# A change to a kernel

A Trainium2 kernel in raw Bass. Each change is traced through the code before it is run; then its result is given, and at the end why.

## The inputs

The reference program's inputs, by name, type and shape:

~~~text
x: float32 [1250, 768]
src: int32 [20000]
dst: int32 [20000]
L0_gnn_norm_g: float32 [768]
L0_gnn_norm_b: float32 [768]
L0_gnn_W1: float32 [768, 768]
L0_gnn_a_src1: float32 [4, 192]
L0_gnn_a_dst1: float32 [4, 192]
L0_gnn_b1: float32 [768]
L0_gnn_W2: float32 [768, 192]
L0_gnn_a_src2: float32 [2, 96]
L0_gnn_a_dst2: float32 [2, 96]
L0_gnn_b2: float32 [192]
L0_gnn_Wu: float32 [960, 768]
L0_gnn_bu: float32 [768]
L0_mix_w_qkv: float32 [768, 2304]
L0_mix_w_proj: float32 [768, 768]
L0_mix_b_proj: float32 [768]
L0_ffn_router_w: float32 [768, 8]
L0_ffn_w_gate: float32 [8, 768, 768]
L0_ffn_w_up: float32 [8, 768, 768]
L0_ffn_w_down: float32 [8, 768, 768]
L0_ffn_ws_gate: float32 [768, 384]
L0_ffn_ws_up: float32 [768, 384]
L0_ffn_ws_down: float32 [384, 768]
L0_ffn_sg_w: float32 [768, 1]
L0_ffn_sg_b: float32 [1]
~~~

## The kernel

This version passes the check below. Parts that the changes do not touch are left out, as marked.

~~~python
from contextlib import ExitStack
import concourse.bass as bass
from concourse import mybir
F32 = mybir.dt.float32
BF16 = mybir.dt.bfloat16
F16 = mybir.dt.float16
I32 = mybir.dt.int32
U32 = mybir.dt.uint32
U16 = mybir.dt.uint16
ALU = mybir.AluOpType
ACT = mybir.ActivationFunctionType
AX = mybir.AxisListType
P = 128
# ... lines 14 to 16 left out
ARENA = 52900
# ... lines 18 to 20 left out
        self.eng, self.sem, self.n = eng, sem, 0
# ... lines 22 to 25 left out
    def wait(self, but=0):
        if self.n > but:
            self.eng.wait_ge(self.sem, self.n - but)
def gps_layer(nc, x, src, dst, norm_g, norm_b, W1, a_src1, a_dst1, b1, W2, a_src2, a_dst2, b2, Wu, bu,
              w_qkv, w_proj, b_proj, router_w, w_gate, w_up, w_down, ws_gate, ws_up, ws_down, sg_w, sg_b,
              out):
    N, D = x.shape
# ... lines 33 to 50 left out
    NTM = -(-((2 * N + NE * (HP - 1)) // HP) // 2)
    assert T * NT == N and T * EC == E and T <= P and G <= 512 and NTM % 2 == 1
    assert C1 == 2 * C2 and H1 * C1 == D and NCH == 186
    with ExitStack() as ctx:
        def sem(name):
            return ctx.enter_context(nc.semaphore(name))
        arena = ctx.enter_context(nc.sbuf_tensor("arena", [P, ARENA], F32))
        ps = [ctx.enter_context(nc.psum_tensor(f"bank{i}", [P, 512], F32)) for i in range(8)]
# ... lines 59 to 71 left out
        ident = small(P)
# ... lines 73 to 214 left out
        NF = NT * D // FW
# ... lines 216 to 241 left out
        xgb = take(2 * D).rearrange("p (b n) -> p b n", b=2)
        xgT = take(2 * D).rearrange("p (b k n) -> p b k n", b=2, k=KD)
        EWW = KD * D
        EW = [(SMALL + WBO + i * EWW, SMALL + w) for i, w in enumerate((0, EWW, V12 + NT * D + KD * N + KD * HG - EWW))]
# ... lines 246 to 252 left out
        hh = take(2 * D).rearrange("p (b n) -> p b n", b=2)
        hT = take(2 * D).rearrange("p (b k n) -> p b k n", b=2, k=KD)
# ... lines 255 to 304 left out
        same = hh[:, 1, 0:P]
        block = ctx.enter_context(nc.Block())
        tp, dv, sc, pl = nc.tensor, nc.vector, nc.scalar, nc.gpsimd
        rowsplit = [(0, T // 5 * 5 - 5), (T - 5, 5)]
        def rows_dma(q, to, frm, s):
            for a, n in rowsplit:
                q.dma_start(to[a:a + n], frm[a:a + n]).then_inc(s, 16)
# ... lines 312 to 390 left out
        s_rowout = sem("rows_out")
        s_srow = [sem(f"score_row_in{b}") for b in range(2)]
        s_ab = sem("dst_rows_in")
        s_u = sem("head_u")
        s_t = sem("head_t")
        s_e = sem("head_exp")
        s_pt = sem("head_p")
        s_ptused = sem("head_p_used")
        s_hout = sem("head_out")
        s_o2p = sem("out2T_psum")
        s_o2 = sem("out2T_copied")
        s_o2ones = sem("out2T_ones")
        s_wub = sem("wub_in")
        s_fin = sem("gnn_psum")
        s_fin_taken = sem("gnn_taken")
        s_dve = sem("dve_step")
        s_pool = sem("pool_step")
        ROWSETS = [("s", 0, H1)] + [("ab", H1 + H2 + 2 * n, 2) for n in range(H1)] + [("s", H1, H2)] \
            + [("ab", H1 + H2 + 2 * n, 2) for n in range(H1, H1 + H2)]
        AB = [1, 2, 3, 4, 6, 7]
        S2 = 5
        PIECES = [(0, 4), (4, 4), (8, 2)]
        def side_mask(st):
            return 1 if 2 <= st < NT - 1 else 0
        SIDE_START1 = (0, 0, 11, 9)
        def side_layer1(h, st):
            return ((0, 1, 1, 1, 1, 1, 1, 1, 1, 0), (2, 1, 1, 1, 0, 0, 0, 0, 0, 0),
                    (2, 1, 1, 1, 1, 0, 0, 0, 0, 0), (2, 0, 0, 0, 0, 0, 0, 0, 0, 0))[h][st]
        SIDE_START2 = (3, 7, 8, 9)
        def side_layer2(h, st):
            return ((0, 1, 1, 1, 0, 0, 0, 0, 0, 0), (0,) * 10)[h][st]
        SIDE_END = 2
        AHEAD = 6
        def maxima(n, st):
            return ((0, 1, 2, 1, 2, 1, 1, 2, 1, 1), (1, 1, 1, 1, 1, 0, 1, 0, 0, 0), (1, 2, 1, 1, 1, 0, 0, 0, 0, 0),
                    (0,) * 10, (0, 1, 1, 1, 1, 0, 0, 0, 0, 0), (0,) * 10)[n][st]
        def rows_place(n):
            first = 0 if n < H1 else H1
            done = NT + AHEAD
            for m in range(first, n):
                for st in range(NT):
                    done += maxima(m, st)
                    if done >= (n - first + 1) * NT:
                        return m, st
            raise AssertionError(n)
        CHUNKS = [1, 2, 3, 0, 0, 1, 2, 3]
        NB = NF
        def mix_bank(t):
            return 6 if t == NT - 1 else 2
        def side_bank(u):
            n = sum(side_mask(st) for st in range(NT))
            return 6 + u % 2 if u < n else 5 + (u - n + 2) % 3
        assert sum(side_mask(s) for s in range(NT)) + sum(SIDE_START1) + sum(SIDE_START2) + SIDE_END + sum(
            side_layer1(h, s) for h in range(H1) for s in range(NT)) + sum(side_layer2(h, s) for h in range(H2) for s in range(NT)) == 2 * NF
        s_ws = sem("shared_weights_in")
        s_wsu = sem("shared_up_in")
        s_sgb = sem("sg_bias_in")
        s_xf = sem("xf_ready")
        s_lg = sem("logits_copied")
        s_picked = sem("picked")
        s_epre = sem("slot_psum")
        s_et = sem("expert_changes")
        s_sloti = sem("row_slots")
        s_rows = sem("rows_scattered")
        s_exin = sem("softmax_in")
        s_exout = sem("softmax_exp")
        s_sgp = sem("shared_gate_psum")
        s_sup = sem("shared_up_psum")
        s_ssil = sem("shared_silu")
        s_sh = sem("shared_h")
        s_shT = sem("shared_hT_psum")
        s_shTs = sem("shared_hT_sb")
        s_sdn = sem("shared_down_psum")
        s_sout = sem("shared_added")
        s_ew = [sem(f"expert_w{i}_in") for i in range(3)]
        s_xg = [sem(f"slot_rows_in{b}") for b in range(2)]
# ... lines 467 to 479 stand in the diff
        s_padout = sem("slot_info_padded")
        s_tokid = sem("token_ids")
        s_gate = sem("gates_ready")
        s_info = sem("slot_info_scattered")
        s_infoin = sem("slot_info_in")
        s_accz = sem("acc_cleared")
        s_accin = sem("out_rows_in")
        s_accout = sem("out_rows_added")
        def over_tiles(eng, tile):
            tile(0, 0)
            tile(1, 1)
            with eng.Fori(1, NTM // 2 - 1) as i:
                tile(2 * i, 0)
                tile(2 * i + 1, 1)
            for j in range(NTM - 3, NTM):
                tile(j, j % 2)
        def first_two(j):
            return isinstance(j, int) and j < 2
        def use(j, b):
            return (j - b) // 2 + 1 if isinstance(j, int) else None
        def wait_use(eng, s, j, b, each, ago=0):
            if isinstance(j, int):
                eng.wait_ge(s, each * ((j - b) // 2 + 1 - ago))
            else:
                eng.wait_ge(s, (j - b) * (each // 2) + each * (1 - ago))
        def ffn_sync(sp):
            sp.wait_ge(s_ptused, NT * (H1 + H2))
            sp.wait_ge(s_fe, 2 * NF)
            sp.dma_start(wsg[:, :, HS:HS + NE], router_w.rearrange("(k p) n -> p k n", p=P)).then_inc(s_ws, 16)
            sp.dma_start(wsg[:, :, HS + NE:HG], sg_w.rearrange("(k p) n -> p k n", p=P),
                         allow_slow_non_contiguous=True).then_inc(s_ws, 16)
            sp.dma_start(wsg[:, :, 0:HS], ws_gate.rearrange("(k p) n -> p k n", p=P)).then_inc(s_ws, 16)
            sp.dma_start(wsd[:, :, :], ws_down.rearrange("(k p) n -> p k n", p=P)).then_inc(s_ws, 16)
            sp.wait_ge(s_zero, 16 * (NTM + 1))
            sp.dma_start(sgb[0:T], sg_b.partition_broadcast(T)).then_inc(s_sgb, 16)
            sp.wait_ge(s_fin, 2 * NT)
            sp.dma_start(wsu, ws_up.rearrange("(k p) n -> p k n", p=P)).then_inc(s_wsu, 16)
            def load_expert(b, i):
                w = (w_gate, w_up, w_down)[i]
                sp.dma_start(ew[b][i], w[(NE - 1) * b].rearrange("(k p) n -> p k n", p=P)).then_inc(s_ew[i], 16)
            load_expert(0, 0)
            load_expert(0, 1)
            def store_rows(t):
                sp.wait_ge(s_sout, 2 * (t + 1))
                rows_dma(sp, out_rows[:, t].rearrange("p (c n) -> p c n", n=FW), x2[0:T, t], s_fout)
            for t in range(2):
                store_rows(t)
            sp.wait_ge(s_rows, 16 * 2 * NT)
            load_expert(1, 0)
            for t in range(2, 4):
                store_rows(t)
            sp.wait_ge(s_sup, NT)
            load_expert(1, 1)
            load_expert(1, 2)
            sp.wait_ge(s_sh, NT)
            load_expert(0, 2)
            for t in range(4, NT):
                store_rows(t)
            sp.wait_ge(s_info, 16 * 2 * NT)
            sp.wait_ge(s_padout, 16)
            sp.dma_start(slot_info[0:HP], info_dram.rearrange("(j h p) c -> p j h c", h=2, p=HP)).then_inc(s_infoin, 16)
            sp.dma_start(info_last, info_dram[(NTM - 1) * P:NTM * P]).then_inc(s_infoin, 16)
            sp.wait_ge(s_et, 2)
            sp.wait_ge(s_fout, 32 * NT)
            for c in range(NB1):
                at_step = sp.value_load(change_i[0:1, 0, c:c + 1], min_val=0, max_val=NTM)
                e = sp.value_load(change_i[0:1, 1, c:c + 1], min_val=0, max_val=NE - 1)
                to = [sp.value_load(change_i[0:1, 2 + i, c:c + 1], min_val=0, max_val=ARENA - EWW) for i in range(3)]
                for i, (w, done, each) in enumerate(((w_gate, s_g, 2), (w_up, s_up, 2), (w_down, s_y, 1))):
                    sp.wait_ge(s_ew[i], 16 * (c + 2))
                    if i == 2:
                        sp.wait_ge(s_ew[0], 16 * (c + 3))
                    sp.wait_ge(done, at_step * each + 1)
                    sp.dma_start(arena[:, bass.ds(to[i], EWW)].rearrange("p (k n) -> p k n", k=KD),
                                 w[bass.ds(e, 1)].rearrange("e (k p) n -> p (e k) n", p=P)).then_inc(s_ew[i], 16)
            for i in range(3):
# ... lines 556 to 598 left out
            pl.indirect_dma_start(out[:, :], ids, accb[:, 0], None, bounds_check=N - 1, oob_is_err=False).then_inc(s_accout, 16)
            pool.wait_ge(s_accout, 16 * (2 * NTM - 1))
        def ffn_pe(pe, xf_turn):
            pe.wait_ge(s_ws, 64)
            def shared_gate(t):
                pe.wait_ge(s_xta, XA + t + 1)
                pe.wait_ge(s_xtd, t + 1)
                if t >= 2:
                    pe.wait_ge(s_lg, t - 1)
                for k in range(KD):
                    ins = tp.matmul(ps[t % 2][0:T, 0:HG], xfT[:, k, t * T:(t + 1) * T], wsg[:, k, :],
                                    start=(k == 0), stop=(k == KD - 1))
                ins.then_inc(s_sgp, 1)
            def shared_up(t):
                if t >= 2:
                    pe.wait_ge(s_sh, t - 1)
                elif t == 0:
                    pe.wait_ge(s_wsu, 16)
                for k in range(KD):
                    ins = tp.matmul(ps[2 + t % 2][0:T, 0:HS], xfT[:, k, t * T:(t + 1) * T], wsu[:, k, :],
                                    start=(k == 0), stop=(k == KD - 1))
                ins.then_inc(s_sup, 1)
            def shared_turn(t):
                pe.wait_ge(s_sh, t + 1)
                if t >= 2:
                    pe.wait_ge(s_shTs, t - 1)
                for k in range(KS):
                    ins = tp.transpose(ps[4 + t % 2][:, k * T:(k + 1) * T], sg_h[0:T, t % 2, k * P:(k + 1) * P], ident[0:T, 0:T])
                ins.then_inc(s_shT, 1)
            def shared_down(t):
                pe.wait_ge(s_shTs, t + 1)
                for hf in range(2):
                    if t >= 1:
                        pe.wait_ge(s_sout, 2 * (t - 1) + hf + 1)
                    for k in range(KS):
                        ins = tp.matmul(ps[6 + hf][0:T, 0:384], sg_hT[:, t % 2, k, :], wsd[:, k, hf * 384:(hf + 1) * 384],
                                        start=(k == 0), stop=(k == KS - 1))
                    ins.then_inc(s_sdn, 1)
            for t in range(NT):
                if t + 3 < NT:
                    xf_turn(t + 3)
                shared_gate(t)
            shared_up(0)
            pe.wait_ge(s_picked, 1)
            for t in range(NT):
                ins = tp.matmul(ps[6][0:NE, 0:1], picked[0:T, t, :], ones_b[0:T, 0:1], start=(t == 0), stop=(t == NT - 1))
            ins.then_inc(s_cnt, 1)
            shared_up(1)
            pe.wait_ge(s_chunks, 2)
            tp.matmul(ps[6][0:T, 8:9 + NE], ech_b[0:NE, 0:1].to_broadcast([NE, T]), tri[0:NE, 0:NE + 1],
                      start=True, stop=True).then_inc(s_starts, 1)
            pe.wait_ge(s_startrow, 3)
            o = ps[5][0:T, 0:NT * NE].rearrange("p (t e) -> p t e", t=NT)
            tp.matmul(o, tri[0:T, 0:T], picked[0:T], start=True, stop=False)
            for t in range(NT - 1):
                n = NT - 1 - t
                tp.matmul(o[:, t + 1:NT], ones_b[0:T, 0:T], picked[0:T, t:t + 1].to_broadcast([T, n, NE]),
                          start=False, stop=False)
            tp.matmul(o, ones_b[0:1, 0:T], estart[0:1, 0:NE].unsqueeze(1).to_broadcast([1, NT, NE]),
                      start=False, stop=True).then_inc(s_epre, 1)
            shared_up(2)
            shared_turn(0)
            pe.wait_ge(s_sloti, 1)
            for t in range(3, NT):
                shared_up(t)
                shared_turn(t - 2)
                shared_down(t - 3)
            for t in range(NT, NT + 3):
                if t - 2 < NT:
                    shared_turn(t - 2)
                shared_down(t - 3)
            pe.wait_ge(s_sout, 2 * NT)
            def x_transposes(j, b):
                wait_use(pe, s_xg[b], j, b, 16)
                for i in range(2):
                    for k in range(3):
                        ins = tp.transpose(ps[6 + i][:, k * P:(k + 1) * P], xgb[:, b, (3 * i + k) * P:(3 * i + k + 1) * P], ident)
# ... lines 676 to 686 stand in the diff
                                    ew[h][i][:, k, n * 384:(n + 1) * 384], start=(k == 0), stop=(k == KD - 1))
                return ins
            def tile(j, b):
                loads = pe.value_load(loads_i[0:1, bass.ds(j, 1)], min_val=32, max_val=16 * (NB1 + 2))
                pe.wait_ge(s_xTs, 2 * j + 2)
                for m in range(2):
                    pe.wait_ge(s_ew[m], loads)
                    for i in range(2):
# ... lines 695 to 715 stand in the diff
            pe.wait_ge(s_et, 2)
            x_transposes(0, 0)
            over_tiles(pe, tile)
            pe.wait_ge(s_last, 4)
            for o in range(2):
                tp.matmul(ps[7 - o][:, 0:384], same, gs[:, 1, o * 384:(o + 1) * 384], start=True, stop=True).then_inc(s_last, 1)
        def ffn_act(act):
            def take_xf(t):
                act.wait_ge(s_xt, 2 * (NT + t) + 1)
                sc.activation(xfT[:, 0:3, t * T:(t + 1) * T], ps[4][:, 0:3 * T].rearrange("p (k n) -> p k n", k=3),
                              ACT.Copy).then_inc(s_xta, 1)
            act.wait_ge(s_stats, 5)
            sc.activation(std[0:T, 0:5], mv[0:T, 0:5, 1], ACT.Sqrt, bias=epst[0:T]).then_inc(s_std, 1)
            for t in range(3):
                take_xf(t)
            act.wait_ge(s_stats, 6)
            sc.activation(std[0:T, 5:NT], mv[0:T, 5:NT, 1], ACT.Sqrt, bias=epst[0:T]).then_inc(s_std, 1)
            for t in range(NT):
                if t + 3 < NT:
                    take_xf(t + 3)
                act.wait_ge(s_sgp, t + 1)
                sc.activation(sg_s[0:T, t], ps[t % 2][0:T, 0:HS], ACT.Silu).then_inc(s_ssil, 1)
            act.wait_ge(s_exin, 1)
            sc.activation(ex[0:T], ex[0:T], ACT.Exp)
            sc.activation(ex2[0:T], ex2[0:T], ACT.Exp).then_inc(s_exout, 1)
            act.wait_ge(s_sgb, 16)
            sc.activation(alpha[0:T], lg[0:T, :, NE], ACT.Sigmoid, bias=sgb[0:T]).then_inc(s_exout, 1)
            for t in range(NT):
                act.wait_ge(s_shT, t + 1)
                if t >= 2:
                    act.wait_ge(s_sdn, 2 * (t - 1))
                sc.activation(sg_hT[:, t % 2].rearrange("p k n -> p (k n)"), ps[4 + t % 2][:, 0:KS * T], ACT.Copy).then_inc(s_shTs, 1)
            def load_x(j, b):
                act.dma_start(xgb[:, b], xg_dram[bass.ds(j * P, P)]).then_inc(s_xg[b], 16)
            def take_x(j, b):
                for i in range(2):
                    act.wait_ge(s_slot_xT, 2 * j + 1 + i)
                    sc.activation(xgT[:, b, 3 * i:3 * i + 3].rearrange("p k n -> p (k n)"), ps[6 + i][:, 0:384],
                                  ACT.Copy).then_inc(s_xTs, 1)
# ... lines 755 to 769 stand in the diff
            act.wait_ge(s_rows, 16 * 2 * NT)
            load_x(0, 0)
            load_x(1, 1)
            take_x(0, 0)
            over_tiles(act, tile)
        def ffn_dve(dve, step, add_out, mean_var):
            stt = dv.scalar_tensor_tensor
            def normalise(t):
                dv.tensor_scalar(xf[0:T, t].rearrange("p (c n) -> p c n", n=FW), x2[0:T, t], mv[0:T, t, 0:1], rstd[0:T, t:t + 1], ALU.subtract, ALU.mult)\
                    .then_inc(s_xf, 1)
            def take_xf(t):
                dve.wait_ge(s_xt, 2 * (NT + t) + 2)
                dv.tensor_copy(xfT[:, 3:6, t * T:(t + 1) * T], ps[5][:, 0:3 * T].rearrange("p (k n) -> p k n", k=3)).then_inc(s_xtd, 1)
            def logits(t):
                dve.wait_ge(s_ssil, t + 1)
                dv.tensor_copy(lg[0:T, t], ps[t % 2][0:T, HS:HG]).then_inc(s_lg, 1)
            for t in range(5):
                add_out(t)
            mean_var(0, 5).then_inc(s_stats, 1)
            add_out(5)
            dve.wait_ge(s_std, 5)
            step(dv.reciprocal(rstd[0:T, 0:5], std[0:T, 0:5]))
            step.wait()
            normalise(0)
            normalise(1)
            add_out(6)
            normalise(2)
            take_xf(0)
            add_out(7)
            normalise(3)
            take_xf(1)
            add_out(8)
            normalise(4)
            take_xf(2)
            add_out(9)
            mean_var(5, NT).then_inc(s_stats, 1)
            take_xf(3)
            dve.wait_ge(s_std, 6)
            step(dv.reciprocal(rstd[0:T, 5:NT], std[0:T, 5:NT]))
            step.wait()
            normalise(5)
            take_xf(4)
            normalise(6)
            take_xf(5)
            normalise(7)
            dve.wait_ge(s_zero, 16 * (NTM + 1))
            logits(0)
            normalise(8)
            logits(1)
            take_xf(6)
            normalise(9)
            logits(2)
            take_xf(7)
            logits(3)
            take_xf(8)
            logits(4)
            take_xf(9)
            for t in range(5, NT):
                logits(t)
            dve.wait_ge(s_lg, NT)
            for t in range(NT):
                step(dv.max(mx8[0:T, t], lg[0:T, t, 0:NE]))
            step.wait()
            for t in range(NT):
                step(dv.max_index(ix8[0:T, t], mx8[0:T, t], lg[0:T, t, 0:NE]))
            step.wait()
            step(dv.tensor_copy(ixf[0:T], ix8[0:T, :, 0:2].rearrange("p t k -> p k t")))
            step.wait()
            for k in range(2):
                step(dv.tensor_tensor(oh[0:T, k], iota[0:T, 0:NE].unsqueeze(1).to_broadcast([T, NT, NE]),
                                      ixf[0:T, k].unsqueeze(2).to_broadcast([T, NT, NE]), ALU.is_equal))
            step.wait()
            dv.tensor_tensor(picked[0:T], oh[0:T, 0], oh[0:T, 1], ALU.add).then_inc(s_picked, 1)
            m0 = mx8[0:T, :, 0:1]
            step(dv.tensor_tensor(ex[0:T], lg[0:T, :, 0:NE], m0.to_broadcast([T, NT, NE]), ALU.subtract))
            dv.tensor_tensor(ex2[0:T], mx8[0:T, :, 0:2], m0.to_broadcast([T, NT, 2]), ALU.subtract).then_inc(s_exin, 1)
            def shared_h(t):
# ... lines 847 to 917 left out
            step(dv.tensor_tensor(slotf[0:T], slotf[0:T], slot_c[0:T], ALU.add))
            step(dv.tensor_scalar(slot_c[0:T], slot_c[0:T], -4.0, chb_[0:T, 1:2], ALU.mult, ALU.add))
            step.wait()
            step(dv.tensor_tensor(slot_c[0:T], slot_c[0:T], slot_d[0:T], ALU.mult))
            step.wait()
            dv.tensor_tensor(sloti[0:T], slotf[0:T], slot_c[0:T], ALU.add).then_inc(s_sloti, 1)
            def order_changes():
                ids = iota[0:1, 1:NE]
                step(dv.tensor_scalar(chu[0:1], cht[0:1], float(NTM), None, ALU.is_ge))
                step(dv.tensor_tensor(che[0:1], ids, isr[0:1], ALU.subtract))
                step(dv.tensor_scalar(chk[0:1], ids, -2.0, 15.0, ALU.mult, ALU.add))
                step.wait()
                step(dv.tensor_tensor(chk[0:1], chk[0:1], isr[0:1], ALU.mult))
                step.wait()
                step(dv.tensor_tensor(chk[0:1], chk[0:1], ids, ALU.add))
                step(dv.tensor_scalar(chc[0:1], cht[0:1], 16.0, None, ALU.mult))
                step.wait()
                step(dv.tensor_tensor(chk[0:1], chk[0:1], chc[0:1], ALU.add))
                step.wait()
                step(dv.tensor_tensor(chm[0:1], chk[0:1].unsqueeze(1).to_broadcast([1, NB1, NB1]),
                                      chk[0:1].unsqueeze(2).to_broadcast([1, NB1, NB1]), ALU.is_lt))
                step(dv.tensor_tensor(stepm[0:1], cht[0:1].unsqueeze(1).to_broadcast([1, NTM, NB1]),
                                      iota[0:1, 0:NTM].unsqueeze(2).to_broadcast([1, NTM, NB1]), ALU.is_le))
                step.wait()
                step(dv.tensor_reduce(chr_[0:1], chm[0:1], AX.X, ALU.add))
                step(dv.tensor_reduce(stepw[0:1], stepm[0:1], AX.X, ALU.add))
            def list_changes():
                step.wait()
                step(dv.tensor_tensor(cho[0:1], chr_[0:1].unsqueeze(1).to_broadcast([1, NB1, NB1]),
                                      iota[0:1, 0:NB1].unsqueeze(2).to_broadcast([1, NB1, NB1]), ALU.is_equal))
                dv.tensor_scalar(loads_i[0:1], stepw[0:1], 16.0, 32.0, ALU.mult, ALU.add).then_inc(s_et, 1)
                step(stt(out=cht[0:1], in0=chu[0:1], scalar=-2.0, in1=cht[0:1], op0=ALU.mult, op1=ALU.add))
                for v in range(5):
                    what = (cht, che)[v] if v < 2 else chc
                    if v >= 2:
                        to = EW[v - 2]
                        step(dv.tensor_scalar(chc[0:1], isr[0:1], float(to[1] - to[0]), float(to[0]), ALU.mult, ALU.add))
                        step.wait()
                        step(stt(out=chc[0:1], in0=chu[0:1], scalar=float(SPARE[v - 2] - to[0]), in1=chc[0:1],
                                 op0=ALU.mult, op1=ALU.add))
                    step.wait()
                    step(dv.tensor_tensor(chm[0:1], cho[0:1], what[0:1].unsqueeze(1).to_broadcast([1, NB1, NB1]), ALU.mult))
                    step.wait()
                    step(dv.tensor_reduce(chv[0:1], chm[0:1], AX.X, ALU.add))
                    step.wait()
                    ins = dv.tensor_copy(change_i[0:1, v], chv[0:1])
                    if v < 4:
                        step(ins)
                ins.then_inc(s_et, 1)
            def gates():
                step(dv.tensor_reduce(esum[0:T], ex[0:T], AX.X, ALU.add))
                step.wait()
                step(dv.reciprocal(erec[0:T], esum[0:T]))
                step.wait()
                step(dv.tensor_tensor(pk[0:T], ex2[0:T], erec[0:T].unsqueeze(2).to_broadcast([T, NT, 2]), ALU.mult))
                step.wait()
                step(dv.tensor_reduce(psum2[0:T], pk[0:T], AX.X, ALU.add))
                step.wait()
                step(dv.reciprocal(prec[0:T], psum2[0:T]))
                step(dv.tensor_scalar(oma[0:T], alpha[0:T], -1.0, 1.0, ALU.mult, ALU.add))
                step.wait()
                step(dv.tensor_tensor(prec[0:T], prec[0:T], oma[0:T], ALU.mult))
                step.wait()
                dve.wait_ge(s_tokid, 1)
                for k in range(2):
                    dv.tensor_tensor(token_info[0:T, k, :, 0], pk[0:T, :, k], prec[0:T], ALU.mult).then_inc(s_gate, 1)
            shared_h(2)
            dve.wait_ge(s_exout, 2)
            for t in range(3, NT):
                shared_h(t)
                shared_out(t - 3)
                if t == 3:
                    gates()
                if t == 4:
                    order_changes()
                if t == 5:
# ... lines 994 to 999 stand in the diff
                    dve.wait_ge(s_silu, 2 * j + 1 + i)
# ... lines 1001 to 1009 stand in the diff
                dve.wait_ge(s_accin, 16 * (2 * j + h + 1))
                for o in range(2):
                    cols = accb[0:HP, h, o * 384:(o + 1) * 384]
# ... lines 1013 to 1019 stand in the diff
                dv.tensor_copy(gs[:, 1, 384:768], ps[5][:, 0:384]).then_inc(s_last, 1)
                dve.wait_ge(s_accin, 16 * (2 * NTM - 1))
                for o in range(2):
# ... lines 1023 to 1039 stand in the diff
            sp.dma_start(ei[0:T, 0:EC], src.rearrange("(p c) -> p c", p=T)).then_inc(s_edges, 16)
            sp.dma_start(ei[0:T, EC:2 * EC], dst.rearrange("(p c) -> p c", p=T)).then_inc(s_edges, 16)
            def rows_in(g):
                rows_dma(sp, xs[0:T, 2 * g:2 * g + 2], x_rows[:, 2 * g:2 * g + 2], s_x[g])
            def key_weights(hf, done):
                sp.dma_start(wkv[:, 0, :, hf * 384:(hf + 1) * 384],
                             w_qkv[:, D + hf * 384:D + (hf + 1) * 384].rearrange("(k p) n -> p k n", p=P)).then_inc(done, 16)
            rows_in(0)
            key_weights(0, s_wb[0])
            rows_in(1)
            key_weights(1, s_wk1)
            for g in range(2, 5):
                rows_in(g)
            sp.dma_start(wkv[:, 1], w_qkv[:, 2 * D:3 * D].rearrange("(k p) n -> p k n", p=P)).then_inc(s_wb[1], 16)
            sp.wait_ge(s_const, 9)
            sp.dma_start(table_dram.rearrange("(p c) o -> p (c o)", p=P), zeros[:, 0:NCH]).then_inc(s_zero, 16)
            for j in range(NTM):
                sp.dma_start(xg_dram[j * P:(j + 1) * P], zeros).then_inc(s_zero, 16)
            sp.wait_ge(s_xta, XA)
            sp.dma_start(w1[:, :, :], W1.rearrange("(k p) n -> p k n", p=P)).then_inc(s_w1, 16)
            for h in range(H2):
                sp.dma_start(w2x[0:C2, :, h * (C2 + 1):h * (C2 + 1) + C2],
                             W2[:, h * C2:(h + 1) * C2].rearrange("(q p) n -> p q n", p=C2)).then_inc(s_w1, 16)
            sp.dma_start(a2bc[0:C2, 0:2 * C2], a_src2.rearrange("h c -> (h c)").partition_broadcast(C2)).then_inc(s_w1, 16)
            sp.dma_start(a2bc[0:C2, 2 * C2:4 * C2], a_dst2.rearrange("h c -> (h c)").partition_broadcast(C2)).then_inc(s_w1, 16)
            sp.dma_start(xnT_dram, xnT.rearrange("p k n -> p (k n)")).then_inc(s_spill, 16)
            sp.wait_ge(s_scat, 16 * NSC)
            sp.dma_start(scattered, table_dram.rearrange("(p c) o -> p (c o)", p=P)).then_inc(s_scin, 16)
            sp.wait_ge(s_tabin, 3)
            sp.wait_ge(s_w2a, 3)
            sp.dma_start(wq[:, :, :], w_qkv[:, 0:D].rearrange("(k p) n -> p k n", p=P)).then_inc(s_wq, 16)
            def load_chunk(w, i):
                c = CHUNKS[i]
                sp.dma_start(wchunk[:, i % 2], w[:, c * FW:(c + 1) * FW].rearrange("(k p) n -> p k n", p=P)).then_inc(s_wb[i % 2], 16)
            def load_xrow(u):
                t, c = u % NT, CHUNKS[u // NT]
                if u >= NX:
                    if u - NX < NB:
                        sp.wait_ge(s_mst[u % NX], 32 * (u // NX))
                    else:
                        sp.wait_ge(s_fe, u - NX + 1)
                rows_dma(sp, xrow[0:T, u % NX], x_rows[:, t, c * FW:(c + 1) * FW], s_xrow[u % NX])
            def load_result(c):
                sp.wait_ge(s_ptused, (c + 1) * NT)
                rows_dma(sp, x2[0:T, :, c], mixed_dram[:, :, c * FW:(c + 1) * FW], s_x[c])
            sp.wait_ge(s_qps, KD * NG)
            sp.wait_ge(s_mixps, NT)
            sp.wait_ge(s_acc, NCH)
            load_chunk(w_proj, 0)
            load_chunk(w_proj, 1)
            for u in range(NX - 1):
                load_xrow(u)
            for u in range(NF):
                t, c = u % NT, CHUNKS[u // NT]
                sp.wait_ge(s_fe, u + 1)
                if u < NB:
                    rows_dma(sp, mixed_dram[:, t, c * FW:(c + 1) * FW], xrow[0:T, u % NX], s_mst[u % NX])
                if u + NX - 1 < NF:
                    load_xrow(u + NX - 1)
                if t == NT - 1 and u // NT + 2 < NF // NT:
                    load_chunk(w_proj, u // NT + 2)
            sp.dma_start(xnT2.rearrange("p k n -> p (k n)"), xnT_dram).then_inc(s_spill, 16)
            for i in (4, 5):
                load_chunk(Wu[0:D], i)
            for b in range(NX):
                sp.wait_ge(s_mst[b], 32 * len(range(b, NB, NX)))
            load_result(0)
            load_result(1)
            load_result(2)
            sp.wait_ge(s_fe, 5 * NT)
            load_chunk(Wu[0:D], 6)
            load_result(3)
            sp.wait_ge(s_fe, 6 * NT)
            load_chunk(Wu[0:D], 7)
            sp.wait_ge(s_big, H1 + H2)
            for h in range(H2):
                sp.dma_start(wub[0:C2, h], Wu[D + h * C2:D + (h + 1) * C2]).then_inc(s_wub, 16)
# ... lines 1117 to 1120 left out
        def _(pool):
            step = Chain(pool, s_pool)
            pl.memset(rowsin, 0.0).then_inc(s_rowz, 1)
            step(pl.memset(ident, 0.0))
# ... lines 1125 to 1131 left out
            pl.affine_select(out=ident, in_=ident, compare_op=ALU.not_equal, fill=1.0, base=0,
# ... lines 1133 to 1157 left out
        def _(pe):
            pe.wait_ge(s_const, 9)
            pe.wait_ge(s_cin, 96)
            tp.transpose(ps[7][:, 0:38], rowsin[0:38, :], ident[0:38, 0:38]).then_inc(s_colps, 1)
            def turn_x(t):
                pe.wait_ge(s_xn, t + 1)
                for hf in range(2):
                    if t:
                        pe.wait_ge(s_xta, 2 * (t - 1) + hf + 1)
                    for i in range(3):
                        k = 3 * hf + i
                        ins = tp.transpose(ps[2 + hf][:, i * T:(i + 1) * T], xs[0:T, t, k * P:(k + 1) * P], ident[0:T, 0:T])
                    ins.then_inc(s_xt, 1)
# ... lines 1171 to 1232 left out
            turn_x(0)
            turn_x(1)
            key_product(0, 0)
            key_product(1, 0)
            turn_x(2)
            turn_x(3)
# ... lines 1239 to 1244 left out
            for t in range(4, NT):
                turn_x(t)
# ... lines 1247 to 1280 left out
            def w1_turn(h, i):
# ... lines 1282 to 1288 left out
                for b in range(3):
                    ins = tp.transpose(ps[i % 2][0:C2, b * P:(b + 1) * P], w1[:, 3 * (i % 2) + b, c:c + C2], ident)
# ... lines 1291 to 1357 left out
            def turn_rows(i, col):
# ... lines 1359 to 1367 left out
                tp.transpose(ps[5][0:ROWSETS[i][2] * NT, 0:T], col, ident[0:T, 0:T]).then_inc(s_rowps, 1)
            def turn_mix(t):
                pe.wait_ge(s_mixn, 2 * t + 2)
                for hf in range(2):
# ... lines 1372 to 1375 left out
                    for i in range(3):
                        k = 3 * hf + i
                        ins = tp.transpose(ps[4 + hf][:, i * T:(i + 1) * T], mixrow[0:T, t % 2, k * P:(k + 1) * P], ident[0:T, 0:T])
# ... lines 1379 to 1406 left out
            def side_units(n):
                for _ in range(n):
# ... lines 1409 to 1424 left out
                    frm = mixT if u < NF else xnT2
                    for k in range(KD):
                        ins = tp.matmul(ps[side_bank(u)][0:T, 0:FW], frm[:, k, t * T:(t + 1) * T], wchunk[:, c % 2, k, :],
# ... lines 1428 to 1433 left out
            for st in range(NT):
# ... lines 1435 to 1437 left out
                for dt in range(NT):
                    ins = tp.transpose(ps[(st % 2) * 3 + dt // 4][0:T, (dt % 4) * T:(dt % 4 + 1) * T],
                                       tbuf[0:T, st % 2, dt * T:(dt + 1) * T], ident[0:T, 0:T])
# ... lines 1441 to 1467 left out
            def turn_out(h, i):
# ... lines 1469 to 1473 left out
                for d in range(m):
                    ins = tp.transpose(ps[bank][0:C2, d * T:(d + 1) * T], out2[0:T, a + d, h, :], ident[0:T, 0:T])
# ... lines 1476 to 1504 left out
            def xf_turn(t):
                pe.wait_ge(s_xf, t + 1)
                for hf in range(2):
                    if t:
                        pe.wait_ge((s_xta, s_xtd)[hf], (XA, 0)[hf] + t)
                    for i in range(3):
                        k = 3 * hf + i
                        ins = tp.transpose(ps[4 + hf][:, i * T:(i + 1) * T], xf[0:T, t, k * P:(k + 1) * P], ident[0:T, 0:T])
# ... lines 1513 to 1520 left out
        def _(act):
# ... lines 1522 to 1530 left out
            sc.activation(cols, ps[7][:, 0:38], ACT.Copy).then_inc(s_cols, 1)
            def ln_std(n):
                lo, hi = LN_GROUPS[n]
                act.wait_ge(s_stats, n + 1)
                sc.activation(std[0:T, lo:hi], mv[0:T, lo:hi, 1], ACT.Sqrt, bias=epst[0:T]).then_inc(s_std, 1)
            def take_x(t):
                for hf in range(2):
                    act.wait_ge(s_xt, 2 * t + hf + 1)
                    sc.activation(xnT[:, 3 * hf:3 * hf + 3, t * T:(t + 1) * T],
                                  ps[2 + hf][:, 0:3 * T].rearrange("p (k n) -> p k n", k=3), ACT.Copy).then_inc(s_xta, 1)
            def key_exp(t, hf):
# ... lines 1542 to 1545 left out
                sc.activation(kexp[0:T, i % 2], ps[i % 2][0:T, 0:384], ACT.Exp)
                sc.activation(krelu[0:T, i % 2], ps[i % 2][0:T, 0:384], ACT.Relu).then_inc(s_kexp, 1)
            ln_std(0)
            take_x(0)
            take_x(1)
# ... lines 1551 to 1553 left out
            take_x(2)
            take_x(3)
# ... lines 1556 to 1560 left out
            for t in range(4, NT):
                take_x(t)
            act.wait_ge(s_stats, 4)
            sc.activation(std2[0:T], var2[0:T], ACT.Sqrt, bias=epst[0:T]).then_inc(s_std, 1)
            for t in range(NT):
                if t == 2:
                    act.wait_ge(s_rankfree, RJ)
                    act.wait_ge(s_starts, 2)
                    sc.activation(words(SMALL + COUNTS, CW16)[0:T], zeros[0:T, 0:1].to_broadcast([T, CW16]), ACT.Copy).then_inc(s_cz, 1)
                for hf in range(2):
# ... lines 1571 to 1573 left out
                    sc.activation(vbuf[0:T, t % 2, 3 * hf:3 * hf + 3, 0:P], ps[2 + hf][0:T, 0:384].rearrange("p (k n) -> p k n", k=3),
                                  ACT.Copy).then_inc(s_vsb, 1)
# ... lines 1576 to 1578 left out
            def take_w1t(h, i):
# ... lines 1580 to 1582 left out
                sc.activation(w1T[0:C2, h % 2, i // 2, 0:384], ps[0][0:C2, 0:384], ACT.Copy).then_inc(s_w1ta, 1)
# ... lines 1584 to 1587 left out
            for h in range(H1):
                for kp in range(3):
                    g = 3 * h + kp
                    if g % 2 == 0:
                        act.wait_ge(s_w12p, g + 1)
                        sc.activation(w12x[:, 2 * kp:2 * kp + 2, h, :], ps[2][:, 0:2 * VW].rearrange("p (k n) -> p k n", k=2),
                                      ACT.Copy).then_inc(s_w12a, 1)
# ... lines 1595 to 1599 left out
            for k in range(KD):
                act.wait_ge(s_biasp, k + 2)
                sc.activation(w12x[:, k], w12x[:, k], ACT.Copy, scale=gcol[:, k:k + 1]).then_inc(s_w12s, 1)
            def take_mixT(t):
                for hf in range(2):
                    act.wait_ge(s_mixTp, 2 * t + hf + 1)
                    sc.activation(mixT[:, 3 * hf:3 * hf + 3, t * T:(t + 1) * T],
                                  ps[4 + hf][:, 0:3 * T].rearrange("p (k n) -> p k n", k=3), ACT.Copy).then_inc(s_mixT, 1)
            def take_rows(i):
# ... lines 1609 to 1612 left out
                sc.activation(rowst[0:n * NT, 0:T], ps[5][0:n * NT, 0:T], ACT.Copy).then_inc(s_row, 1)
# ... lines 1614 to 1631 left out
            for g in range(NG):
                for mb in range(KD):
# ... lines 1634 to 1639 left out
                    sc.activation(qexp[:, q % 2], ps[q % 2][:, 0:QN], ACT.Exp)
                    sc.activation(qrelu[:, q % 2], ps[q % 2][:, 0:QN], ACT.Relu).then_inc(s_qexp, 1)
                    if g and mb % 3 == 2:
                        take_mixT(2 * (g - 1) + mb // 3)
            def count_floats(st):
                if st >= 2:
                    act.wait_ge(s_mskT, st - 1)
                sc.activation(tbuf[0:T, st % 2], counts[0:T, st, 0:N], ACT.Copy).then_inc(s_cf, 1)
# ... lines 1648 to 1660 left out
            def lower(n, st):
# ... lines 1662 to 1667 left out
                sc.activation(tbuf[0:T, j % NTB3], abbuf[0:T, n % 2, 0], ACT.Identity, bias=s02[0:T, n % 2, st:st + 1]).then_inc(s_u, 1)
            def heads(H, first, aside):
# ... lines 1670 to 1672 left out
                for n in range(first, first + H):
                    for st in range(NT):
# ... lines 1675 to 1679 left out
                        sc.activation(tbuf[0:T, j % NTB3], tbuf[0:T, j % NTB3], ACT.Exp).then_inc(s_e, 1)
# ... lines 1681 to 1688 left out
            def take_out(h, i):
                a, m = PIECES[i]
                act.wait_ge(s_o2p, 3 * h + i + 1)
                sc.activation(out2T[0:C2, h, a * T:(a + m) * T], ps[4 if h == 0 else (0, 1, 4)[i]][0:C2, 0:m * T], ACT.Identity,
# ... lines 1693 to 1706 left out
        def _(dve):
# ... lines 1708 to 1903 left out
            for t in range(NT):
                dv.tensor_copy(counts[0:T, t, t * T:(t + 1) * T], ident[0:T, 0:T]).then_inc(s_cz, 1)
# ... lines 1906 to 2183 left out
~~~

## The check

Each version is built for the chip and then run in the instruction-level simulator with its race detector on. The run must end, and the outputs must be finite and agree with the reference within bounds. A version can fail by a data race, a semaphore race, a deadlock, NaN or inf, wrong values, a read of memory that it has not written, or a refusal by the build. The simulator fills memory that was never written with NaN and refuses most reads of bytes that still belong to an earlier tile.

## Change 1, to the kernel above

~~~diff
--- before.py
+++ after.py
@@ -467,13 +467,11 @@
         s_g = sem("gate_psum")
         s_up = sem("up_psum")
         s_slot_xT = sem("slot_xT_psum")
-        s_ht = sem("hT_psum")
         s_y = sem("y_psum")
         s_silu = sem("silu_ready")
         s_xTs = sem("slot_xT_sb")
         s_h = sem("h_ready")
-        s_hTa = sem("hT_copied_act")
-        s_hTs = sem("hT_copied_dve")
+        s_hTs = sem("hT_sb")
         s_yd = sem("y_added")
         s_last = sem("last_step")
         s_fout = sem("out_rows_written")
@@ -676,11 +674,6 @@
                         if isinstance(j, int) and j == 0 and 3 * i + k < 4 and k < 2 and (i, k) != (1, 1):
                             ins.then_inc((s_g, s_up, s_y)[2 * i + k], 1)
                     ins.then_inc(s_slot_xT, 1)
-            def h_transposes(j, b, i):
-                pe.wait_ge(s_h, 2 * j + 1 + i)
-                for k in range(3):
-                    ins = tp.transpose(ps[i][:, k * P:(k + 1) * P], hh[:, b, (3 * i + k) * P:(3 * i + k + 1) * P], ident)
-                ins.then_inc(s_ht, 1)
             def product(bank, frm, b, k, i, n):
                 for h in range(2):
                     ins = tp.matmul(ps[bank][HP * h:HP * h + HP, 0:384], frm[:, b, k, HP * h:HP * h + HP],
@@ -695,21 +688,15 @@
                         for k in range(KD):
                             ins = product(2 * m + i, xgT, b, k, m, i)
                         ins.then_inc((s_g, s_up)[m], 1)
-                h_transposes(j, b, 0)
-                if not (isinstance(j, int) and j == NTM - 1):
-                    x_transposes(j + 1, 1 - b)
-                else:
+                if isinstance(j, int) and j == NTM - 1:
                     pe.wait_ge(s_last, 1)
                     tp.transpose(ps[6][:, 0:P], rows_f.to_broadcast([P, P]), ident).then_inc(s_slot_xT, 1)
-                h_transposes(j, b, 1)
                 pe.wait_ge(s_ew[2], loads)
                 if not (isinstance(j, int) and j == 0):
                     pe.wait_ge(s_yd, 4 * j)
                 for k in range(KD):
-                    if k == 0:
-                        pe.wait_ge(s_hTa, j + 1)
-                    if k == 3:
-                        pe.wait_ge(s_hTs, j + 1)
+                    if k % 3 == 0:
+                        pe.wait_ge(s_hTs, 2 * j + 1 + k // 3)
                     for o in range(2):
                         ins = product(4 + o, hT, b, k, 2, o)
                 ins.then_inc(s_y, 1)
@@ -755,15 +742,14 @@
             def tile(j, b):
                 last = isinstance(j, int) and j == NTM - 1
                 if not (isinstance(j, int) and j + 2 >= NTM):
+                    act.wait_ge(s_xTs, 2 * j + 2)
                     load_x(j + 2, b)
                 for i in range(2):
                     act.wait_ge(s_g, 2 * j + 2 + i)
+                    if i == 0 and not (isinstance(j, int) and j < 2):
+                        act.wait_ge(s_h, 2 * j - 2)
                     sc.activation(gs[:, b, i * 384:(i + 1) * 384], ps[i][:, 0:384], ACT.Silu).then_inc(s_silu, 1)
-                act.wait_ge(s_ht, 2 * j + 1)
-                sc.activation(hT[:, b, 0:3].rearrange("p k n -> p (k n)"), ps[0][:, 0:384], ACT.Copy).then_inc(s_hTa, 1)
-                if not last:
-                    take_x(j + 1, 1 - b)
-                else:
+                if last:
                     act.wait_ge(s_h, 2 * j)
                     act.wait_ge(s_y, j + 2)
                     sc.activation(gs[:, 1, 0:384], ps[4][:, 0:384], ACT.Copy).then_inc(s_last, 1)
@@ -994,6 +980,12 @@
                     list_changes()
             for t in range(NT - 3, NT):
                 shared_out(t)
+            Q = 32
+            def turn_blocks(to, rows, r):
+                for f in range(P // Q):
+                    frm = rows[r * Q:(r + 1) * Q].rearrange("p (k f c) -> p f k c", f=P // Q, c=Q)[:, f]
+                    ins = dv.transpose(to[f * Q:(f + 1) * Q, :, r * Q:(r + 1) * Q], frm)
+                return ins
             def take_h(j):
                 b = j % 2
                 for i in range(2):
@@ -1001,9 +993,16 @@
                     dve.wait_ge(s_up, 2 * j + 2 + i)
                     dv.tensor_tensor(hh[:, b, i * 384:(i + 1) * 384], ps[2 + i][:, 0:384], gs[:, b, i * 384:(i + 1) * 384],
                                      ALU.mult).then_inc(s_h, 1)
-            def take_hT(j):
-                dve.wait_ge(s_ht, 2 * j + 2)
-                dv.tensor_copy(hT[:, j % 2, 3:6].rearrange("p k n -> p (k n)"), ps[1][:, 0:384]).then_inc(s_hTs, 1)
+                    dve.wait_ge(s_h, 2 * j + 1 + i)
+                    for r in range(P // Q):
+                        ins = turn_blocks(hT[:, b, 3 * i:3 * i + 3], hh[:, b, i * 384:(i + 1) * 384], r)
+                    ins.then_inc(s_hTs, 1)
+            def turn_x(j):
+                b = j % 2
+                dve.wait_ge(s_xg[b], 16 * (j // 2 + 1))
+                for r in range(P // Q):
+                    ins = turn_blocks(xgT[:, b], xgb[:, b], r)
+                ins.then_inc(s_xTs, 2)
             def add_rows(j, h):
                 if h == 0:
                     dve.wait_ge(s_y, j + 2)
@@ -1013,7 +1012,7 @@
                     stt(out=cols, in0=ps[4 + o][HP * h:HP * h + HP, 0:384], scalar=slot_info[0:HP, j, h, 0:1], in1=cols,
                         op0=ALU.mult, op1=ALU.add).then_inc(s_yd, 1)
             def last_rows():
-                dve.wait_ge(s_slot_xT, 2 * NTM + 1)
+                dve.wait_ge(s_slot_xT, 3)
                 dv.tensor_scalar(same, ps[6][:, 0:P], rows_f[:, 0:1], info_last[:, 0:1], ALU.is_equal, ALU.mult).then_inc(s_last, 1)
                 dve.wait_ge(s_h, 2 * NTM - 2)
                 dve.wait_ge(s_y, NTM + 1)
@@ -1023,17 +1022,18 @@
                     dve.wait_ge(s_last, 5 + o)
                     cols = accb[:, 0, o * 384:(o + 1) * 384]
                     dv.tensor_tensor(cols, cols, ps[7 - o][:, 0:384], ALU.add).then_inc(s_yd, 1)
+            turn_x(1)
             for j in range(NTM - 1):
                 take_h(j)
-                take_hT(j)
                 if j == 0:
                     dve.wait_ge(s_infoin, 32)
                     dv.tensor_copy(rows_f, info_last[:, 1:2].bitcast(I32)).then_inc(s_last, 1)
                     dve.wait_ge(s_last, 1)
+                if j + 2 < NTM:
+                    turn_x(j + 2)
                 add_rows(j, 0)
                 add_rows(j, 1)
             take_h(NTM - 1)
-            take_hT(NTM - 1)
             last_rows()
         @block.sync
         def _(sp):
~~~

### Trace

**Step 1. Hunks in order.**
- Semaphores: `s_ht` and `s_hTa` go. `s_hTs` is renamed and now counts two per tile.
- PE: `h_transposes` is removed (banks 0 and 1, waits on `s_h`). `x_transposes(j + 1, 1 - b)` inside `tile` is removed. The `rows_f` transpose into ps[6] stays for the last tile. The down product waits on `s_hTs` at `2j+1` and `2j+2`.
- ACT: a wait `s_xTs >= 2j+2` precedes `load_x(j + 2, b)`. A wait `s_h >= 2j-2` precedes Silu for j >= 2. The hT copy and `take_x(j + 1, ...)` are removed.
- DVE: `turn_blocks` is added. `take_h` now transposes hh to hT. `turn_x(j)` transposes xgb to xgT and adds 2 to `s_xTs`.
- `last_rows` waits `s_slot_xT >= 3`.
- DVE main loop: `turn_x(1)` before it, `turn_x(j + 2)` inside it.
- Unchanged: PE `x_transposes(0, 0)` and ACT `take_x(0, 0)`.

**Step 2. Do the block transposes give the full transpose?** For hT, `rows` is [128, 384]. A row block r viewed as `p f k c` at f gives [32, 3, 32], element (p, k, c) from column 128k+32f+c. The output `to[32f:32f+32, :, 32r:32r+32]` is [32, 3, 32]. Each 32×32 block lands at partition 32f+c, column 32r+p, the transposed place. For x, k runs over 6. The Trainium skill gives VectorE a 32×32 block transpose, SBUF to SBUF, which is the form used. Each call has one input, and every start is a multiple of 32. The skill does not say which dtypes it takes; nothing printed contradicts it. The values are right.

**Step 3. Is hh visible to the transposes?** They follow the multiply on the same engine, and VectorE order alone does not make a read-after-write safe. The added `dve.wait_ge(s_h, 2 * j + 1 + i)` closes this: only the hh multiplies raise `s_h`, reaching 1, 2 for j=0, 3, 4 for j=1 and 2j+1+i in general.

**Step 4. Do the waits removed with `h_transposes` leave banks 0 to 3 open?** For tile 1, PE rewrites ps[0..3]. In tile 0's down product it waits `s_hTs` 1 and 2. Those follow `s_h` 1 and 2, whose multiplies read ps[2], ps[3] and waited for `s_silu` 1 and 2, the Silu reads of ps[0], ps[1]. At j=7 the values are 15 and 16 and the chain is the same. Banks are free before the next tile.

**Step 5. Is hT rewritten too early?** Tile 2 writes hT[:,0], which PE read for tile 0. DVE has passed `add_rows(0, 0)` with `s_y >= 2`; the preliminary increment gives 1 and tile 0's product gives 2. For the last tile, `add_rows(NTM-3, 0)` waited `s_y >= NTM-1`. Closed.

**Step 6. gs reuse.** Silu at tile 2 rewrites gs[:,0] after `s_h >= 2`; tile 0 ends at exactly 2. At tile 3 the wait is 4. The last tile's ACT copy into gs[:,1] waits `s_h >= 2(NTM-1)`, which covers tile NTM-2. Good.

**Step 7. xgb and xgT reuse.** `turn_x(2)` comes after `take_h(0)`, which waited `s_up` 2 and 3. PE issues gate before up and its matmuls complete in program order, so all reads of xgT[:,0] are over. `turn_x(2)` waits `s_xg[0] >= 32`, the second load. That load follows `take_x(0, 0)` on ACT, which waited for both `s_slot_xT` increments, so PE had read xgb[:,0]. `load_x(3, 1)` waits `s_xTs >= 4`, which needs `turn_x(1)`. For later j, `2j+2` needs `turn_x(j)`. No overwrite is found.

**Step 8. Who raises `s_xTs` to 2?** PE's `tile(0, 0)` has `pe.wait_ge(s_xTs, 2 * j + 2)`, so it waits for 2 and then reads xgT[:,0]. ACT's `take_x(0, 0)` writes that buffer in two halves, each ending `.then_inc(s_xTs, 1)`. DVE's `turn_x(1)` writes xgT[:,1] and ends `ins.then_inc(s_xTs, 2)`. Is that DVE increment ordered after PE's wait, or after ACT's copies?

`turn_x(1)` waits only for `s_xg[1] >= 16`. ACT issues `load_x(1, 1)` before `take_x(0, 0)`, so the load does not wait for the copies. On DVE, `turn_x(1)` follows the last `shared_out`, which is also what releases PE through `s_sout >= 2 * NT`. From there PE transposes x(0) after `s_xg[0]`, then ACT copies, while DVE turns x(1) in parallel. No line in `turn_x(1)` waits on `s_slot_xT`, `s_xTs` or `s_g`. Nothing connects the branches before PE's wait.

**Step 9. The schedules this allows.** If ACT is first, the values are 1, 2, then 4, as intended. If PE's transposes of x(0) or ACT's copies are late, DVE brings the count to 2 before either ACT copy. PE then passes and reads xgT[:,0] while ACT may still be writing it. A mix, ACT 1 then DVE to 3, also satisfies the wait with half the tile missing. Load order rescues nothing, since `turn_x(1)` waits only for its own load and not for ACT's copies. The likely timing favours ACT, since DVE has 16 transposes, but that is not an order. In the old code every increment of `s_xTs` came from ACT in sequence, so the wait had one meaning.

**Step 10. Later waits on it.** At tile 1 the wait for 4 needs both sources, since `turn_x(2)` is behind `take_h(0)` and so behind tile 0. From there DVE alone raises the count. Only the first wait for 2 is ambiguous, in PE and in ACT's `tile(0, 0)`; ACT's is harmless to data because its own copies precede it.

**Step 11. Counts and deadlock.** `s_slot_xT` gets 2 from `x_transposes(0, 0)` and 1 from the `rows_f` transpose, matching 3. `turn_x(j+2)` needs `load_x(j+2)`, issued at the start of ACT's tile j, which needs `turn_x(j)`, already behind DVE. No cycle. `same` overwrites hh[:,1], last read by DVE itself for tile NTM-2.

**Step 12. Weighing.** Data layout, bank reuse and progress hold. The flaw is the first `s_xTs >= 2`, which unordered ACT and DVE increments can each meet. The unprotected xgT[:,0] read follows from that same wait, so the semaphore race is met first and a data race is the second candidate. Usual timing would give correct values, but a detector checking order should reject it.

Verdict before the run: it fails with a semaphore race (chance of passing: 9 in 100).

### Result

The version failed with a semaphore race.

~~~text
SemaphoreRace: DVE (I-12856) increments semaphore 240:slot_xT_sb from 2 to 4 and is not ordered after Activation (I-7214)'s wait for it >= 2, which can be met by Activation (I-7210) (incremented it to 1), Activation (I-7212) (incremented it to 2) and also by this update: on hardware the wait may pass after either.
~~~

## Trying a fix

Steps 8 to 10 found it: I-12856 is the increment of `turn_x(1)`, I-7210 and I-7212 are those of `take_x(0, 0)`, and I-7214 is the wait in ACT's `tile(0, 0)`. DVE must come after both ACT increments; one wait there also protects PE's first wait.

~~~diff
--- before.py
+++ after.py
@@ -1023,4 +1023,5 @@
                     cols = accb[:, 0, o * 384:(o + 1) * 384]
                     dv.tensor_tensor(cols, cols, ps[7 - o][:, 0:384], ALU.add).then_inc(s_yd, 1)
+            dve.wait_ge(s_xTs, 2)
             turn_x(1)
             for j in range(NTM - 1):
~~~

DVE's first increment now follows the two ACT increments that both waits for 2 count, so neither wait can be met by it. Later increments come from DVE in sequence. No cycle appears: `take_x(0, 0)` needs PE's `x_transposes(0, 0)`, whose `s_sout` and `s_et` counts DVE has already supplied. The remaining risk is a hidden fault in later tiles or in the values of the block transposes, which the stopped run may not have reached. Chance of passing: 86 in 100.

The patched version passed the check.

The pass confirms the order: DVE waits for ACT's two copies, so both first waits have one meaning; the patched version was not run on a chip. That DVE supplies the `s_sout` counts rests on the body of `shared_out`, which is left out; the passing run shows that no deadlock came. It cures the fault and keeps the change. It gives up the overlap of `turn_x(1)` with x(0)'s turn; by the rule below, a wait before its last transpose, which carries the increment, would also do (not run). "DVE must come after both ACT increments" is too strong for the whole of `turn_x(1)`: it is its increment, on the last transpose, that needs this order.

## Why change 1 failed

For a wait for at least a count, an increment that it did not count is safe when it is ordered after the wait, or after the increments that the wait counted; here it was ordered after neither. Before the change ACT alone raised `s_xTs`, in sequence. On a chip, PE's wait could pass on DVE's increment and PE could read `xgT[:, 0]` before ACT has written it, so wrong values are possible (not run).

The trace in hindsight. The forecast before the run was right. Step 8 decided it, and step 10 rightly added ACT's wait in `tile(0, 0)`, the one the message names; PE's wait, put first, is exposed too by the code. The recounts hold: 16 transposes in `turn_x`, `s_slot_xT` reaching 3, `s_hTs` 15 and 16 at j=7. The possible data race of step 12 is absent from the patched version, where tile 0's wait is met by ACT alone. Its pass also settles, for the simulator, the dtype doubt of step 2, and it bears out the bank, buffer and progress arguments of steps 4 to 7 and 11.

To carry over. When part of the work behind a counting semaphore moves to another engine, list every increment and check, for each wait, that every increment it does not count is ordered after the wait or after the increments that it counts. Check the first trip above all, where the old producer remains.
